# A change to a kernel

A Trainium2 kernel in raw Bass. Each change is traced through the code before it is run; then its result is given, and at the end why.

## The inputs

From the reference program:

~~~python
kernel_name = 'mk_conv_attn_hybrid_d2_conv_nchw768_r4_f5f95c'
~~~

The reference program's inputs, by name, type and shape:

~~~text
x: float32 [8, 192, 16, 16]
L0_conv_conv_w: float32 [192, 220]
L0_conv_conv_b: float32 [192]
L1_attn_wq: float32 [192, 192]
L1_attn_wk: float32 [192, 192]
L1_attn_wv: float32 [192, 192]
L1_ffn_Wg: float32 [8, 192]
L1_ffn_bg: float32 [8]
L1_ffn_W1: float32 [8, 469, 192]
L1_ffn_W2: float32 [8, 469, 192]
L1_ffn_W3: float32 [8, 192, 469]
~~~

## The kernel

This version passes the check below. Parts that the changes do not touch are left out, as marked.

~~~python
from contextlib import ExitStack
import concourse.bass as bass
from concourse import mybir
F32 = mybir.dt.float32
F32R = mybir.dt.float32r
BF16 = mybir.dt.bfloat16
I32 = mybir.dt.int32
U32 = mybir.dt.uint32
ALU = mybir.AluOpType
ACT = mybir.ActivationFunctionType
AX_X = mybir.AxisListType.X
P = 128
IMAGES = 8
SIDE = 16
PIX = SIDE * SIDE
C = 192
CA, CB = P, C - P
HALVES = PIX // P
TILES = IMAGES * HALVES
GROUPS = 32
KERNEL = 7
REACH = KERNEL // 2
NEAR = P + 4 * SIDE
EDGE = REACH * SIDE + REACH
REACHED = 2 * EDGE + 1
TAPS = REACHED + 1
GROW = NEAR + EDGE
SHEAR = GROW + 1
HALF_SPAN = P * SHEAR
# ... lines 30 to 38 stand in the diff
FT = 4
W12 = 2 * FE
W3C = FT * C
STAGE = 2 * W12 + W3C
WALL = 3 * W12 + 2 * W3C
SLOTS = TILES + EXPERTS - 1
PAD = P
REGION = TILES * P + PAD
EMPTY = EXPERTS * REGION
NO_TOKEN = 1 << 20
ROW = C + 4
EPS_NORM = 1e-12
EPS = 1e-5
NEG = -1e30
SM_SCALE = float(C) ** -0.5
AHEAD = 2
# ... lines 55 to 61 stand in the diff
_at = 0
for _n, _w in (("id", P), ("mask", 3 * P), ("wg", 2 * EXPERTS), ("bg", 2 * EXPERTS), ("desc", 2 * EXPERTS), ("base", EXPERTS), ("slot", SLOTS + 1), ("tri", 2 * P)):
    S2[_n] = (_at, _at + _w)
    _at += _w
S2N = _at
def build(nc, x_cm, x_tm, small1, small2, w_all, out):
    xs = nc.dram_tensor("token_rows", (EMPTY + P, ROW), F32).ap()
    near = nc.dram_tensor("near_rows", (IMAGES * IMAGE_SPAN + HALF_SPAN,), F32).ap()
    top = ExitStack()
    with top:
        def sb(name, shape, dt=F32, ctx=top):
            return ctx.enter_context(nc.sbuf_tensor(name, shape, dt))
        def sem(name):
            return top.enter_context(nc.semaphore(name))
        bank = [top.enter_context(nc.psum_tensor(f"bank{i}", [P, 512], F32)) for i in range(8)]
        rows = sb("rows", [P, SLOTS, ROW])
        s2 = sb("small2_sb", [P, S2N])
        stage = sb("stage", [P, 2, STAGE])
        mH = sb("mH", [P, 4 * CA], F32R)
        mL = sb("mL", [P, 2 * CA], F32R)
        vwH = sb("vwH", [P, 2 * C], F32R)
# ... lines 83 to 89 stand in the diff
            return s2[:, S2[name][0]:S2[name][1]]
        ident = c2("id")
        early = ExitStack()
        early.enter_context(nc.sbuf_tensor("early_gap", [P, WALL], F32R))
# ... lines 94 to 105 stand in the diff
        wtap = sb("wtap", [TAPS, C], ctx=early)
        cfH = sb("cfH", [P, 2 * C], F32R, early)
        cfL = sb("cfL", [P, C], F32R, early)
# ... lines 109 to 111 left out
        mv = sb("mv", [P, IMAGES, 2, 2], ctx=early)
        gvar = sb("gvar", [P, IMAGES, 2], ctx=early)
        grs = sb("grs", [P, IMAGES, 2], ctx=early)
# ... lines 115 to 121 stand in the diff
        middle.enter_context(nc.sbuf_tensor("middle_gap", [P, (EXPERTS - 1) * WALL], F32R))
        xn = sb("xn", [P, HALVES, 2 * CA], ctx=middle)
        XH = sb("XH", [P, 2, 2, PIX], F32R, middle)
        XL = sb("XL", [P, 2, 2, PIX], F32R, middle)
        UH = sb("UH", [P, 2, 2, PIX], F32R, middle)
# ... lines 127 to 129 left out
        Pr = sb("probs", [P, 3 * P], ctx=middle)
        PT = sb("probs_t", [P, 3 * P], ctx=middle)
        xn2 = sb("xn2", [P, HALVES, C], ctx=middle)
# ... lines 133 to 143 stand in the diff
        lg = sb("lg", [P, 2, EXPERTS], ctx=middle)
        gmx = sb("gmx", [P, 2], ctx=middle)
        oh = sb("oh", [P, 2, EXPERTS], BF16, middle)
# ... lines 147 to 150 left out
        FH = sb("FH", [P, 2, 2, P], F32R)
        FL = sb("FL", [P, 2, 2, P], F32R)
        gh = sb("gh", [P, 2, FT * P])
        HH = sb("HH", [P, 2, FT, P], F32R)
        HL = sb("HL", [P, 2, FT, P], F32R)
# ... lines 156 to 163 left out
        slot_row = sb("slot_row", [P, SLOTS], I32)
        def on(t, k):
# ... lines 166 to 185 stand in the diff
         exp_ready, pt_ready, pt_copied, o_ready, t2_ready, xn2_ready, t2t_ready, x2_copied, g_ready, oh_ready, pf_ready,
         pos_ready, var_ready, rs_ready, ln_ready, ln1_ready, o_taken, dve2, wall_hi, wall_lo) = (sem(n) for n in (
             "xn_ready", "xt_ready", "xh_ready", "xl_ready", "u_ready", "uh_ready", "ul_ready", "v_ready", "v_copied",
# ... lines 189 to 195 stand in the diff
        out_sent = [sem("out_sent0"), sem("out_sent1")]
        (fx_ready, fxt_ready, fh2_ready, fl2_ready, h1_ready, h_ready, silu_ready, gh_ready, gt_ready, hh_ready, hl_ready, y_ready,
         y_taken, yo_free, dve3) = (sem(n) for n in ("fx_ready", "fxt_ready", "fh2_ready", "fl2_ready", "h1_ready", "h_ready", "silu_ready", "gh_ready",
# ... lines 199 to 201 left out
        def _(sp):
            def load_images(g):
                a, z = GANGS[g]
                sp.dma_start(xcm[:, a:z].rearrange("p b t x -> p b (t x)"), x_cm[a:z].rearrange("b p x -> p b x")).then_inc(cm_in[g], 16)
            conv0, attn0 = S1["cf"][0], S1["wq"][0]
# ... lines 207 to 229 stand in the diff
                to = near[at:at + IMAGE_SPAN].rearrange("(h x) -> h x", h=HALVES)[:, 0:P * GROW].rearrange("h (p c) -> p h c", c=GROW)
                sp.dma_start(to, gram[:, b % 2]).then_inc(near_out[b % 2], 16)
            def taps_from(b):
                if b >= 2:
                    sp.wait_ge(taps_t_ready, b - 1)
                sp.wait_ge(near_out[b % 2], 16 * (b // 2 + 1))
# ... lines 236 to 255 stand in the diff
                    sp.wait_ge(slot_in[par], 16 * k)
                sp.wait_ge(table_ready, 1)
                off = sp.value_load(slot_row[0:1, bass.ds(j, 1)], min_val=0, max_val=EMPTY)
                sp.dma_start(rows[:, bass.ds(j, 1), :].rearrange("p a c -> p (a c)"), xs[bass.ds(off, P), :]).then_inc(slot_in[par], 16)
# ... lines 260 to 264 left out
            load_slot(SLOTS - 1, (SLOTS - 1) % 2, (SLOTS - 1) // 2)
            for par in range(2):
# ... lines 267 to 279 stand in the diff
            nc.gpsimd.memset(rows[:, 0:TILES, C + 3], 0.0).then_inc(filled, 1)
            def group_root(g):
# ... lines 282 to 313 stand in the diff
                for h in range(HALVES):
                    j = 2 * b + h
                    pool.indirect_dma_start(out=xs, out_offset=bass.IndirectOffsetOnAxis(ap=posi[:, j:j + 1].bitcast(U32), axis=0),
                                            in_=rows[:, j], in_offset=None,
                                            bounds_check=EMPTY - 1, oob_is_err=False).then_inc(scattered, 16)
            def token_root(b):
# ... lines 320 to 326 stand in the diff
                pool.wait_ge(wall_hi, e + 1)
                pool.wait_ge(tm_in, 16)
# ... lines 329 to 331 left out
                nc.gpsimd.tensor_tensor(w3[:, :, 1], stage[:, par, 2 * W12:STAGE].rearrange("p (k c) -> p k c", c=C),
                                        w3[:, :, 0].bitcast(F32), ALU.subtract).then_inc(wall_lo, 1)
# ... lines 334 to 357 left out
        def _(sc):
            sc.preload_act_table_set("natural_log_exp_and_others")
            def norm_pixels(b):
                if b >= 2:
                    sc.wait_ge(fl_ready, b - 1)
                for t in range(2):
                    ins = nc.scalar.activation(f32t[:, b % 2, t], xcm[:, b, t], ACT.Identity, scale=grs[:, b, t:t + 1], bias=gnb[:, b, t:t + 1])
                ins.then_inc(f_ready, 1)
            def high_pixels(b):
                sc.wait_ge(f_ready, b + 1)
# ... lines 368 to 409 stand in the diff
                if part == 0:
                    sc.wait_ge(conv_taken, IMAGES)
# ... lines 412 to 421 left out
            def step(t, par, loaded):
# ... lines 423 to 447 left out
                if on(t, 2):
                    sc.wait_ge(t2t_ready, t - 1 + AHEAD)
                    nc.scalar.activation(x2T[:].rearrange("p t x -> p (t x)"), bank[6][:], ACT.Copy).then_inc(x2_copied, 1)
                if loaded is not None:
                    weights_hi(2, t - 1, 1 - par, loaded)
            def norm_image(t):
                sc.wait_ge(xt_ready, t + 1 + AHEAD)
                sc.sem_inc(held, 1)
                for h in range(HALVES):
                    j = 2 * t + (2 + h)
                    src = rows[:, bass.ds(j, 1), 0:C].rearrange("p a c -> p (a c)")
                    nb, rs = (ln1[:, bass.ds(j, 1), k:k + 1].rearrange("p a k -> p (a k)") for k in range(2))
# ... lines 460 to 477 stand in the diff
            for t in range(IMAGES - 1, IMAGES + 3):
                step(t, t % 2, (t - 1) // 2 + 1 if t < IMAGES else None)
# ... lines 480 to 504 left out
        def _(ve):
            steps = [0]
            def link(ins):
                steps[0] += 1
                ins.then_inc(dve, 1)
                ve.wait_ge(dve, steps[0])
            nc.vector.memset(eps_c[:], EPS).then_inc(prep_ready, 1)
            def low_parts(hi, lo, raw, width):
# ... lines 513 to 526 stand in the diff
                nc.vector.tensor_scalar(m[:, :, :, 0], st[:, :, :, 1], -1.0, None, ALU.mult)
                link(nc.vector.tensor_tensor(s, st[:, :, :, 1], st[:, :, :, 1], ALU.mult))
                nc.vector.scalar_tensor_tensor(out=m[:, :, :, 1], in0=st[:, :, :, 2], scalar=2.0 / PIX, in1=s,
                                               op0=ALU.mult, op1=ALU.add).then_inc(gstat_in, 1)
            def group_factors(g):
                a, z = GANGS[g]
                n = z - a
                ve.wait_ge(gstat_ready, g + 1)
                for t in range(2):
                    c0 = 8 * a + 4 * n * t
                    ins = nc.vector.tensor_reduce(mv[:, a:z, t], bank[0][:, c0:c0 + 4 * n].rearrange("p (b e k) -> p b k e", e=2, k=2), AX_X, ALU.add)
                link(ins)
                link(nc.vector.tensor_tensor(gvar[:, a:z], mv[:, a:z, :, 0], mv[:, a:z, :, 0], ALU.mult))
                nc.vector.scalar_tensor_tensor(out=gvar[:, a:z], in0=mv[:, a:z, :, 1], scalar=EPS, in1=gvar[:, a:z],
                                               op0=ALU.add, op1=ALU.subtract).then_inc(gvar_ready, 1)
# ... lines 542 to 600 stand in the diff
            nc.vector.tensor_copy(tri_sb[:], c2("tri"))
            nc.vector.tensor_copy(run[:], c2("base"))
# ... lines 603 to 630 stand in the diff
                    done[0] += 1
                    ins.then_inc(dve2, 1)
                    ve.wait_ge(dve2, LINKS * t + done[0])
                wide = [P, HALVES, EXPERTS]
                if on(t, 2):
                    ve.wait_ge(o_ready, t - 1 + AHEAD)
                    link(nc.vector.reciprocal(rsum[:], ssum[:]))
                if on(t, 0):
# ... lines 639 to 646 stand in the diff
                    nc.vector.tensor_tensor_reduce(out=sc_sb[:, 0:P], in0=bank[3][:, 0:P], in1=c2("mask")[:, 0:P], scale=-SM_SCALE, scalar=-NEG,
                                                   op0=ALU.add, op1=ALU.min, accum_out=nmx[:, 0:1])
                    nc.vector.tensor_tensor_reduce(out=sc_sb[:, P:3 * P], in0=bank[3][:, P:3 * P], in1=c2("mask")[:, P:3 * P], scale=-SM_SCALE,
                                                   scalar=-NEG, op0=ALU.add, op1=ALU.min, accum_out=nmx[:, 1:2]).then_inc(max_ready, 1)
                if on(t, 2):
                    for h in range(HALVES):
                        row = rows[:, bass.ds(2 * t + (h - 4), 1), 0:C].rearrange("p a c -> p (a c)")
                        ins = nc.vector.scalar_tensor_tensor(out=row, in0=bank[5][:, C * h:C * (h + 1)], scalar=rsum[:, h:h + 1], in1=row,
# ... lines 655 to 658 left out
                    for h in range(HALVES):
                        ins = nc.vector.bn_stats(tstat[:, h], rows[:, bass.ds(2 * t + (h - 4), 1), 0:C].rearrange("p a c -> p (a c)"))
# ... lines 661 to 691 left out
                if on(t, 3):
# ... lines 693 to 699 left out
                    nc.vector.tensor_copy(posi[:, bass.ds(2 * t - 6, 2)], pos[:]).then_inc(pos_ready, 1)
                if done[0] < LINKS:
                    ve.sem_inc(dve2, LINKS - done[0])
# ... lines 703 to 710 stand in the diff
            for t in range(IMAGES - 1, IMAGES + 3):
                step(t, t % 2, t <= IMAGES)
# ... lines 713 to 786 left out
        def _(pe):
            gm = c1("gm").rearrange("p (t n) -> p t n", t=2)
            def group_sums(g):
# ... lines 790 to 792 left out
                for m in range(2):
                    c0 = 8 * a + 4 * n * m
                    for t in range(2):
                        mm = nc.tensor.matmul(bank[0][:, c0:c0 + 4 * n], gm[:, t, CA * m:CA * (m + 1)],
                                              mq[:, a:z, t, :, :].rearrange("p b e k -> p b (e k)"), start=(t == 0), stop=(t == 1))
                mm.then_inc(gstat_ready, 1)
            def products(dst, xh_a, xl_a, xh_b, xl_b, y_a, yl_a, y_q, more=False):
                nc.tensor.matmul(dst, xh_a, y_a, start=True, stop=False)
                nc.tensor.matmul(dst, xh_a, yl_a, start=False, stop=False)
# ... lines 802 to 822 stand in the diff
                    pe.wait_ge(conv_taken, b - 1)
                par = b % (LAG + 1)
                for h in range(HALVES):
                    t = slice(P * h, P * (h + 1))
                    dst = bank[6 + b % 2][:, C * h:C * (h + 1)]
                    nc.tensor.matmul(dst, f2[:, par, 0, 0, t], cfH[:, 0:C], start=(h == 0), stop=False)
                    nc.tensor.matmul(dst, f2[:, par, 0, 0, t], cfL[:], start=False, stop=False)
                    nc.tensor.matmul(dst, f2[:, par, 0, 1, t], cfH[:, 0:C], start=False, stop=False)
                    nc.tensor.matmul(dst, f2[:, par, 1, 0, t], cfH[:, C:2 * C], start=False, stop=False)
                    nc.tensor.matmul(dst, f2[:, par, 1, 1, t], cfH[:, C:2 * C], start=False, stop=False)
            def conv_taps(b):
                pe.wait_ge(taps_copied, b + 1)
                for h in range(HALVES):
# ... lines 836 to 848 stand in the diff
                    nc.tensor.matmul(dst, fQ[:, b % 2, q], f2[:, par, 1, 0, p], start=False, stop=False)
                    mm = nc.tensor.matmul(dst, fQ[:, b % 2, q], f2[:, par, 1, 1, p], start=False, stop=True)
                mm.then_inc(gram_ready, 1)
# ... lines 852 to 883 stand in the diff
                pe.sem_inc(s, AHEAD)
            def step(t, par):
                old = 1 - par
                if on(t, 1):
                    pe.wait_ge(ul_ready, t + AHEAD)
                    pe.wait_ge(max_ready, t - 1 + AHEAD)
                    for h in range(HALVES):
                        q, k = slice(P * h, P * (h + 1)), slice(0, P * (h + 1))
                        dst = bank[3][:, P * h:P * h + P * (h + 1)]
# ... lines 893 to 1029 left out
def lay_out(x, conv_w, conv_b, wq, wk, wv, Wg, bg, W1, W2, W3):
# ... lines 1031 to 1044 left out
    gm = (group[:, None] == group[None, :]).astype(f) / (2 * C // GROUPS)
    offs = [(i, i) for i in range(KERNEL)] + [(i, REACH) for i in range(KERNEL)]
    offs += [(i, KERNEL - 1 - i) for i in range(KERNEL)] + [(REACH, i) for i in range(KERNEL)]
    taps, place = np.zeros((P, C), f), np.zeros((P, TAPS), f)
    taps[:len(offs)] = conv_w[:, C:].T
    taps[len(offs)] = conv_b
# ... lines 1051 to 1058 stand in the diff
    assert small1.shape[1] == S1N
    k = np.arange(P)
    causal = np.where(k[None, :] <= k[:, None], 0.0, NEG).astype(f)
# ... lines 1062 to 1065 left out
    s2 = [np.eye(P, dtype=f), mask, a_0b(Wg.T), np.broadcast_to(bg, (P, 2, EXPERTS)), desc, base, slot,
          (k[:, None] < k[None, :]).astype(f), np.ones((P, P), f)]
    small2 = np.concatenate([a.reshape(P, -1) for a in s2], 1)
# ... lines 1069 to 1082 left out
    ins = lay_out(*(np.asarray(a) for a in (x, L0_conv_conv_w, L0_conv_conv_b, L1_attn_wq, L1_attn_wk, L1_attn_wv,
                                            L1_ffn_Wg, L1_ffn_bg, L1_ffn_W1, L1_ffn_W2, L1_ffn_W3)))
# ... lines 1085 to 1094 left out
~~~

## The check

Each version is built for the chip and then run in the instruction-level simulator with its race detector on. The run must end, and the outputs must be finite and agree with the reference within bounds. A version can fail by a data race, a semaphore race, a deadlock, NaN or inf, wrong values, a read of memory that it has not written, or a refusal by the build. The simulator fills memory that was never written with NaN and refuses most reads of bytes that still belong to an earlier tile. The race detector takes semaphore waits and drains, with what follows from them, as order. Queue order serves between TensorE's matmuls and transposes, except in the row-tile case below; on another engine it does not order a compute instruction's write after an earlier compute instruction's read, whatever the distance. It also counts as data races, when nothing orders them, two engines on one PSUM bank and 32-partition quadrant, reads included; two matmuls from different row tiles of one tiling mode into one bank and quadrant; and two Pool instructions in which different Q7 cores both read or both write the same 16 partitions, the cores being counted from each operand's start partition. A wait on an engine's compute instruction covers its earlier compute instructions. Most reads of SBUF or PSUM bytes last written under another tensor's name are refused, padding included.

## Change 1, to the kernel above

~~~diff
--- before.py
+++ after.py
@@ -30,9 +30,8 @@
 IMAGE_SPAN = HALVES * HALF_SPAN
 SKEW = P - (PIX - NEAR) - EDGE
 LAG = 4
-QUARTER = TILES // 4
-GANGS = ((0, 1), (1, 4), (4, 8))
-PADDED = EDGE + PIX + EDGE
+FIRST = 3
+GANGS = ((0, 2), (2, 5), (5, 8))
 EXPERTS = 8
 F = 469
 FE = F + 1
@@ -55,7 +54,7 @@
 S1 = {}
 S2 = {}
 _at = 0
-for _n, _w in (("gm", 4 * CA), ("cf", 2 * C), ("taps", C), ("place", TAPS), ("beside", PIX), ("wq", 4 * CA), ("wk", 4 * CA), ("wv", 2 * C)):
+for _n, _w in (("gm", 4 * CA), ("cf", 2 * C), ("taps", C), ("place", TAPS), ("beside", P), ("wq", 4 * CA), ("wk", 4 * CA), ("wv", 2 * C)):
     S1[_n] = (_at, _at + _w)
     _at += _w
 S1N = _at
@@ -83,7 +82,7 @@
         vwL = sb("vwL", [P, C], F32R)
         tri_sb = sb("tri_sb", [P, 2 * P], BF16)
         eps_c = sb("eps_c", [P, 1])
-        half_c = sb("half_c", [P, HALVES])
+        half_c = sb("half_c", [P, TILES])
         run = sb("run", [P, EXPERTS])
         posi = sb("posi", [P, TILES], I32)
         def c2(name):
@@ -94,12 +93,11 @@
         xcm = sb("xcm", [P, IMAGES, 2, PIX], ctx=early)
         s1 = sb("small1_sb", [P, S1N], ctx=early)
         f32t = sb("f32t", [P, 2, 2, PIX], ctx=early)
+        diag = sb("diag", [P, LAG, HALVES, P], ctx=early)
         f2 = sb("f2", [P, LAG + 1, 2, 2, PIX], F32R, early)
         fQ = sb("fQ", [P, 2, PIX], F32R, early)
-        rnh = sb("rnh", [P, 2, PIX], ctx=early)
-        norm_row = sb("norm_row", [1, 2, PADDED], ctx=early)
-        rnm = sb("rnm", [P, 2, PIX], ctx=early)
-        diag = sb("diag", [P, LAG, HALVES, P], ctx=early)
+        spread = sb("spread", [P, 2, HALVES, P], ctx=early)
+        rnb = sb("rnb", [P, 2, PIX], ctx=early)
         gram = sb("gram", [P, 2, HALVES, GROW], ctx=early)
         taps = sb("taps_sb", [P, 2, HALVES, TAPS], ctx=early)
         tapsT = sb("taps_t", [TAPS, 2, PIX], ctx=early)
@@ -115,7 +113,6 @@
         gnb = sb("gnb", [P, IMAGES, 2], ctx=early)
         ssq = sb("ssq", [P, TILES], ctx=early)
         rn = sb("rn", [P, TILES], ctx=early)
-        root = sb("root", [P, TILES], ctx=early)
         emptyt = sb("emptyt", [P, ROW], ctx=early)
         early.close()
         middle = ExitStack()
@@ -133,11 +130,9 @@
         x2T = sb("x2T", [P, 2, PIX], ctx=middle)
         tstat = sb("tstat", [P, TILES, 6], ctx=middle)
         ln1 = sb("ln1", [P, TILES, 2], ctx=middle)
+        ln1v = sb("ln1v", [P, TILES], ctx=middle)
         ln2 = sb("ln2", [P, HALVES, 2], ctx=middle)
         lnv = sb("lnv", [P, HALVES], ctx=middle)
-        newt = sb("newt", [P, 2, TILES], ctx=middle)
-        logs = sb("logs", [P, TILES], ctx=middle)
-        guess = sb("guess", [P, TILES], ctx=middle)
         rsum = sb("rsum", [P, 2], ctx=middle)
         nmx = sb("nmx", [P, 2], ctx=middle)
         ssum = sb("ssum", [P, 2], ctx=middle)
@@ -166,20 +161,18 @@
             return not isinstance(t, int) or 0 <= t - k < IMAGES
         def c1(name):
             return s1[:, S1[name][0]:S1[name][1]]
-        small1_in, small2_in, tm_in = sem("small1_in"), sem("small2_in"), sem("tm_in")
+        small1_in, ident_in, small2_in, tm_in = sem("small1_in"), sem("ident_in"), sem("small2_in"), sem("tm_in")
         cm_in = [sem(f"cm_in{g}") for g in range(len(GANGS))]
         stage_in = [sem("stage_in0"), sem("stage_in1")]
         empty_out = sem("empty_out")
         near_out = [sem("near_out0"), sem("near_out1")]
         taps_in = [sem("taps_in0"), sem("taps_in1")]
-        rnh_in = [sem("rnh_in0"), sem("rnh_in1")]
         dve = sem("dve_step")
         prep_ready, m_ready, m_split, wsplit_hi, small_split = sem("prep_ready"), sem("m_ready"), sem("m_split"), sem("wsplit_hi"), sem("small_split")
         gstat_in, gstat_ready, gvar_ready, gstd_ready, gnorm_ready = sem("gstat_in"), sem("gstat_ready"), sem("gvar_ready"), sem("gstd_ready"), sem("gnorm_ready")
-        f_ready, fh_ready, fl_ready, fq_ready = sem("f_ready"), sem("fh_ready"), sem("fl_ready"), sem("fq_ready")
+        f_ready, fh_ready, fl_ready, fqh_ready, fql_ready = sem("f_ready"), sem("fh_ready"), sem("fl_ready"), sem("fqh_ready"), sem("fql_ready")
         conv_ready, conv_taken, gram_ready, gram_taken = sem("conv_ready"), sem("conv_taken"), sem("gram_ready"), sem("gram_taken")
-        ssq_ready, ssq_kept, rn_ready, masked = sem("ssq_ready"), sem("ssq_kept"), sem("rn_ready"), sem("masked")
-        rnt_ready, row_ready = sem("rnt_ready"), sem("row_ready")
+        ssq_ready, ssq_kept, rn_ready, spread_ready, rnb_ready, rnb_copied = sem("ssq_ready"), sem("ssq_kept"), sem("rn_ready"), sem("spread_ready"), sem("rnb_ready"), sem("rnb_copied")
         taps_t_ready, taps_copied, wtap_ready, wtap_copied = sem("taps_t_ready"), sem("taps_copied"), sem("wtap_ready"), sem("wtap_copied")
         filled, empty_ready = sem("filled"), sem("empty_ready")
         (xn_ready, xt_ready, xh_ready, xl_ready, u_ready, uh_ready, ul_ready, v_ready, v_copied, s_ready, max_ready,
@@ -189,7 +182,7 @@
              "s_ready", "max_ready", "exp_ready", "pt_ready", "pt_copied", "o_ready", "t2_ready", "xn2_ready", "t2t_ready",
              "x2_copied", "g_ready", "oh_ready", "pf_ready", "pos_ready", "var_ready", "rs_ready", "ln_ready", "ln1_ready", "o_taken", "dve2", "wall_hi", "wall_lo"))
         group_in, attn_in, attn_split = sem("group_in"), sem("attn_in"), sem("attn_split")
-        ln1_var, ln1_log, ln1_guess = sem("ln1_var"), sem("ln1_log"), sem("ln1_guess")
+        ln1_sums, ln1_var, ln1_kept, ln1_root = sem("ln1_sums"), sem("ln1_var"), sem("ln1_kept"), sem("ln1_root")
         held, wall_q = sem("held"), sem("wall_q")
         scattered, table_ready = sem("scattered"), sem("table_ready")
         slot_in = [sem("slot_in0"), sem("slot_in1")]
@@ -207,23 +200,14 @@
             load_images(0)
             sp.dma_start(s1[:, 0:conv0], small1[:, 0:conv0]).then_inc(group_in, 16)
             load_images(1)
-            sp.dma_start(s2[:], small2).then_inc(small2_in, 16)
+            sp.dma_start(s2[:, 0:P], small2[:, 0:P]).then_inc(ident_in, 16)
+            sp.dma_start(s1[:, conv0:attn0], small1[:, conv0:attn0]).then_inc(small1_in, 16)
             load_images(2)
-            sp.dma_start(s1[:, conv0:attn0], small1[:, conv0:attn0]).then_inc(small1_in, 16)
             sp.dma_start(rows[:, 0:TILES, 0:C], x_tm).then_inc(tm_in, 16)
             sp.dma_start(s1[:, attn0:S1N], small1[:, attn0:S1N]).then_inc(attn_in, 16)
-            sp.wait_ge(empty_ready, 1)
-            for e in range(EXPERTS + 1):
-                sp.dma_start(xs[REGION * e:REGION * e + P, :], emptyt[:]).then_inc(empty_out, 16)
+            sp.dma_start(s2[:, P:S2N], small2[:, P:S2N]).then_inc(small2_in, 16)
             def weights_in(e):
                 sp.dma_start(stage[:, e % 2], w_all[e]).then_inc(stage_in[e % 2], 16)
-            def norms_from(b):
-                sp.wait_ge(row_ready, b + 1)
-                if b >= 2:
-                    sp.wait_ge(masked, b - 1)
-                row = norm_row[:, b % 2]
-                window = bass.AP(tensor=row.tensor, offset=row.offset, ap=[row.ap[0], [1, REACHED], [1, PIX]])
-                sp.dma_start(rnh[0:REACHED, b % 2], window).then_inc(rnh_in[b % 2], 16)
             def gram_to(b):
                 sp.wait_ge(gram_taken, b + 1)
                 at = IMAGE_SPAN * b
@@ -236,20 +220,21 @@
                 at = IMAGE_SPAN * b
                 of = near[at:at + HALVES * (HALF_SPAN + SKEW)].rearrange("(h x) -> h x", h=HALVES)[:, 0:HALF_SPAN].rearrange("h (p c) -> p h c", c=SHEAR)
                 sp.dma_start(taps[:, b % 2, :, 0:REACHED], of[:, :, 0:REACHED]).then_inc(taps_in[b % 2], 16)
-            for b in range(IMAGES + 1):
-                if b:
-                    taps_from(b - 1)
-                if b < IMAGES:
-                    norms_from(b)
-                    gram_to(b)
-                if b < 2:
-                    weights_in(b)
+            for b in range(IMAGES):
+                gram_to(b)
+                taps_from(b)
+                if b == 0:
+                    sp.wait_ge(empty_ready, 1)
+                    heads = bass.AP(tensor=xs.tensor, offset=0, ap=[[ROW, P], [REGION * ROW, EXPERTS + 1], [1, ROW]])
+                    sp.dma_start(heads, emptyt[:].rearrange("p (a c) -> p a c", a=1).to_broadcast([P, EXPERTS + 1, ROW])).then_inc(empty_out, 16)
+            weights_in(0)
+            weights_in(1)
             for e in range(2, EXPERTS):
                 sp.wait_ge(wall_lo, e - 1)
                 sp.wait_ge(wall_q, e - 1)
                 weights_in(e)
             sp.wait_ge(scattered, 16 * TILES)
-            sp.wait_ge(empty_out, 16 * (EXPERTS + 1))
+            sp.wait_ge(empty_out, 16)
             sp.wait_ge(table_ready, 1)
             def load_slot(j, par, k):
                 if k is not None:
@@ -267,13 +252,10 @@
                 sp.wait_ge(out_sent[par], 16 * ((SLOTS + 1 - par) // 2))
         @block.gpsimd
         def _(pool):
-            nc.gpsimd.memset(root[:], -0.5).then_inc(filled, 1)
-            nc.gpsimd.memset(half_c[:], -0.5).then_inc(prep_ready, 1)
+            nc.gpsimd.memset(half_c[:], -0.5).then_inc(filled, 1)
             nc.gpsimd.memset(emptyt[:], 0.0).then_inc(filled, 1)
             nc.gpsimd.memset(gram[:].rearrange("p b h c -> p (b h c)"), 0.0).then_inc(filled, 1)
             nc.gpsimd.memset(taps[:].rearrange("p b h c -> p (b h c)"), 1.0).then_inc(filled, 1)
-            nc.gpsimd.memset(rnm[:].rearrange("p b x -> p (b x)"), 1.0).then_inc(filled, 1)
-            nc.gpsimd.memset(norm_row[:].rearrange("p b x -> p (b x)"), 0.0).then_inc(filled, 1)
             pool.wait_ge(filled, 2)
             nc.gpsimd.iota(emptyt[:, C + 2:C + 3].bitcast(I32), pattern=[[0, 1]], base=NO_TOKEN, channel_multiplier=0).then_inc(empty_ready, 1)
             nc.gpsimd.iota(rows[:, 0:TILES, C + 2].bitcast(I32), pattern=[[P, TILES]], base=0, channel_multiplier=1).then_inc(filled, 1)
@@ -282,32 +264,43 @@
                 a, z = GANGS[g]
                 pool.wait_ge(gvar_ready, g + 1)
                 r = grs[:, a:z].rearrange("p b t -> p (b t)")
-                nc.gpsimd.tensor_tensor(r, gvar[:, a:z].rearrange("p b t -> p (b t)"), root[:, 2 * a:2 * z], ALU.pow).then_inc(gstd_ready, 1)
+                nc.gpsimd.tensor_tensor(r, gvar[:, a:z].rearrange("p b t -> p (b t)"), half_c[:, 0:2 * (z - a)], ALU.pow).then_inc(gstd_ready, 1)
                 pool.wait_ge(gstd_ready, g + 1)
                 nc.gpsimd.tensor_tensor(gnb[:, a:z], mv[:, a:z, :, 0], grs[:, a:z], ALU.mult).then_inc(gnorm_ready, 1)
             def pixel_root(b):
                 at = slice(HALVES * b, HALVES * (b + 1))
-                pool.wait_ge(ssq_ready, b + 1)
-                nc.gpsimd.tensor_scalar(ssq[:, at], ssq[:, at], EPS_NORM * EPS_NORM, None, ALU.max).then_inc(ssq_kept, 1)
                 pool.wait_ge(ssq_kept, b + 1)
-                nc.gpsimd.tensor_tensor(rn[:, at], ssq[:, at], root[:, at], ALU.pow).then_inc(rn_ready, 1)
-            def mask_norms(b):
-                pool.wait_ge(rnh_in[b % 2], 16 * (b // 2 + 1))
-                pool.wait_ge(small1_in, 16)
+                nc.gpsimd.tensor_tensor(rn[:, at], ssq[:, at], half_c[:, 0:HALVES], ALU.pow).then_inc(rn_ready, 1)
+            def spread_norms(b):
+                pool.wait_ge(rn_ready, b + 1)
                 if b >= 2:
-                    pool.wait_ge(taps_copied, b - 1)
-                nc.gpsimd.tensor_tensor(rnm[0:REACHED, b % 2], rnh[0:REACHED, b % 2], c1("beside")[0:REACHED], ALU.mult).then_inc(masked, 1)
+                    pool.wait_ge(rnb_ready, b - 1)
+                wide = [P, HALVES, P]
+                nc.gpsimd.tensor_tensor(spread[:, b % 2], ident.rearrange("p (a q) -> p a q", a=1).to_broadcast(wide),
+                                        rn[:, HALVES * b:HALVES * (b + 1)].rearrange("p (h a) -> p h a", a=1).to_broadcast(wide),
+                                        ALU.mult).then_inc(spread_ready, 1)
+            def token_factors(lo, hi, n):
+                pool.wait_ge(ln1_var, hi // HALVES)
+                m, y = ln1[:, lo:hi, 0], ln1[:, lo:hi, 1]
+                nc.gpsimd.tensor_scalar(m, m, -1.0, None, ALU.mult)
+                nc.gpsimd.tensor_scalar(ln1v[:, lo:hi], y, EPS, None, ALU.add).then_inc(ln1_kept, 1)
+                pool.wait_ge(ln1_kept, n)
+                nc.gpsimd.tensor_tensor(y, ln1v[:, lo:hi], half_c[:, 0:hi - lo], ALU.pow).then_inc(ln1_root, 1)
+                pool.wait_ge(ln1_root, n)
+                nc.gpsimd.tensor_tensor(m, m, y, ALU.mult).then_inc(ln1_ready, 1)
             group_root(0)
             group_root(1)
-            for i in range(1, IMAGES + 3):
-                if i == 3:
+            for b in range(IMAGES):
+                pixel_root(b)
+                if b == 0:
+                    pool.wait_ge(ident_in, 16)
+                spread_norms(b)
+                if b == 1:
                     group_root(2)
-                if i <= IMAGES:
-                    pixel_root(i - 1)
-                if i >= 3:
-                    mask_norms(i - 3)
+            token_factors(0, HALVES * FIRST, 1)
+            token_factors(HALVES * FIRST, TILES, 2)
             pool.wait_ge(conv_taken, IMAGES)
-            pool.wait_ge(empty_out, 16 * (EXPERTS + 1))
+            pool.wait_ge(empty_out, 16)
             def scatter_tokens(b):
                 pool.wait_ge(pos_ready, b + 1 + AHEAD)
                 pool.wait_ge(t2_ready, b + 1 + AHEAD)
@@ -320,7 +313,7 @@
                 pool.wait_ge(var_ready, b + 1 + AHEAD)
                 nc.gpsimd.tensor_scalar(lnv[:], ln2[:, :, 1], EPS, None, ALU.add).then_inc(ln_ready, 1)
                 pool.wait_ge(ln_ready, b + 1)
-                nc.gpsimd.tensor_tensor(ln2[:, :, 1], lnv[:], half_c[:], ALU.pow).then_inc(rs_ready, 1)
+                nc.gpsimd.tensor_tensor(ln2[:, :, 1], lnv[:], half_c[:, 0:HALVES], ALU.pow).then_inc(rs_ready, 1)
                 pool.wait_ge(rs_ready, b + 1 + AHEAD)
                 nc.gpsimd.tensor_copy(rows[:, HALVES * b:HALVES * (b + 1), C:C + 2], ln2[:]).then_inc(t2_ready, 1)
             def weights_lo(e, par):
@@ -368,42 +361,40 @@
                 if b > LAG:
                     sc.wait_ge(conv_ready, b - LAG)
                 nc.scalar.activation(f2[:, b % (LAG + 1), :, 0], f32t[:, b % 2], ACT.Copy).then_inc(fh_ready, 1)
-            def take_gram(b):
-                sc.wait_ge(gram_ready, b + 1)
-                sc.wait_ge(rn_ready, b + 1)
-                sc.wait_ge(filled, 3)
                 if b >= 2:
-                    sc.wait_ge(near_out[b % 2], 16 * (b // 2))
-                for h in range(HALVES):
-                    j, c0 = HALVES * b + h, EDGE * (1 - h)
-                    ins = nc.scalar.activation(gram[:, b % 2, h, c0:c0 + NEAR], bank[4 + b % 2][:, NEAR * h:NEAR * (h + 1)], ACT.Copy, scale=rn[:, j:j + 1])
-                ins.then_inc(gram_taken, 1)
-            def take_row(b):
-                sc.wait_ge(rnt_ready, b + 1)
-                sc.wait_ge(filled, 6)
+                    sc.wait_ge(gram_ready, b - 1)
+                nc.scalar.activation(fQ[0:CB, b % 2], f32t[0:CB, b % 2, 1], ACT.Copy).then_inc(fqh_ready, 1)
+            def copy_norms(b):
+                sc.wait_ge(rnb_ready, b + 1)
                 if b >= 2:
-                    sc.wait_ge(rnh_in[b % 2], 16 * (b // 2))
-                c0 = PIX * (b % 2)
-                nc.scalar.activation(norm_row[:, b % 2, EDGE:EDGE + PIX], bank[2][0:1, c0:c0 + PIX], ACT.Copy).then_inc(row_ready, 1)
-            for i in range(IMAGES + 2):
-                if i >= 2:
-                    take_row(i - 2)
-                    take_gram(i - 2)
+                    sc.wait_ge(gram_taken, b - 1)
+                nc.scalar.activation(rnb[:, b % 2], bank[2][:, PIX * (b % 2):PIX * (b % 2 + 1)], ACT.Copy).then_inc(rnb_copied, 1)
+            def copy_taps(b):
+                sc.wait_ge(taps_t_ready, b + 1)
+                if b >= 2:
+                    sc.wait_ge(conv_ready, b - 1)
+                nc.scalar.activation(tapsT[:, b % 2], bank[5][0:TAPS, 0:PIX], ACT.Copy).then_inc(taps_copied, 1)
+            for i in range(IMAGES + LAG):
                 if i < IMAGES:
                     if i in (a for a, _ in GANGS):
                         sc.wait_ge(gnorm_ready, [a for a, _ in GANGS].index(i) + 1)
                     norm_pixels(i)
                     high_pixels(i)
+                if 2 <= i < IMAGES + 2:
+                    copy_norms(i - 2)
+                if i >= LAG:
+                    copy_taps(i - LAG)
                 if i == 1:
                     sc.wait_ge(small1_in, 16)
                     nc.scalar.activation(cfH[:], c1("cf"), ACT.Copy).then_inc(wsplit_hi, 1)
                     sc.wait_ge(wtap_ready, 1)
-                    nc.scalar.activation(wtap[:], bank[1][0:TAPS, 0:C], ACT.Copy).then_inc(wtap_copied, 1)
-            sc.wait_ge(m_ready, 1)
-            nc.scalar.activation(mH[:], bank[0][:], ACT.Copy).then_inc(m_split, 1)
-            sc.wait_ge(attn_in, 16)
-            nc.scalar.activation(vwH[:], c1("wv"), ACT.Copy).then_inc(m_split, 1)
-            sc.wait_ge(empty_out, 16 * (EXPERTS + 1))
+                    nc.scalar.activation(wtap[:], bank[0][0:TAPS, C:2 * C], ACT.Copy).then_inc(wtap_copied, 1)
+                if i == IMAGES + 1:
+                    sc.wait_ge(attn_in, 16)
+                    nc.scalar.activation(vwH[:], c1("wv"), ACT.Copy).then_inc(m_split, 1)
+                    sc.wait_ge(m_ready, 1)
+                    nc.scalar.activation(mH[:], bank[1][:], ACT.Copy).then_inc(m_split, 1)
+            sc.wait_ge(empty_out, 16)
             for s in (xn_ready, xh_ready, exp_ready, x2_copied, uh_ready, pt_copied, v_copied):
                 sc.sem_inc(s, AHEAD)
             def weights_hi(part, e, par, loaded):
@@ -460,18 +451,10 @@
                     nc.scalar.activation(xn[:, h, 0:C], src, ACT.Identity, scale=rs, bias=nb)
                     ins = nc.scalar.activation(xn[:, h, C:2 * CA], src[:, CA:C], ACT.Identity, scale=rs, bias=nb)
                 ins.then_inc(xn_ready, 1)
-            def guess_factors(lo, hi, n):
-                sc.wait_ge(ln1_var, n)
-                nc.scalar.activation(logs[:, lo:hi], ln1[:, lo:hi, 1], ACT.Ln, bias=eps_c[:, 0:1]).then_inc(ln1_log, 1)
-                sc.wait_ge(ln1_log, n)
-                nc.scalar.activation(guess[:, lo:hi], logs[:, lo:hi], ACT.Exp, scale=-0.5).then_inc(ln1_guess, 1)
-            guess_factors(0, QUARTER, 1)
             sc.wait_ge(ln1_ready, 1)
             norm_image(-1)
             for t in range(3):
                 step(t, t % 2, (t - 1) // 2 + 1 if t else None)
-                if t == 0:
-                    guess_factors(QUARTER, TILES, 2)
             with sc.Fori(1, IMAGES // 2 - 1) as i:
                 for u in range(2):
                     step(2 * i + (u + 1), 1 - u, i + 1)
@@ -513,14 +496,13 @@
                 nc.vector.tensor_tensor(lo[:], raw[:, 0:width], hi[:, 0:width].bitcast(F32), ALU.subtract)
                 return nc.vector.tensor_tensor(hi[CB:P, width:2 * width], raw[CB:P, width:2 * width],
                                                hi[CB:P, width:2 * width].bitcast(F32), ALU.subtract)
-            def image_stats(g, a, z):
+            def moments(g):
+                a, z = GANGS[g]
                 ve.wait_ge(cm_in[g], 16)
                 for b in range(a, z):
                     for t in range(2):
                         ins = nc.vector.bn_stats(gst[:, b, t], xcm[:, b, t])
-                return ins
-            def moments(g):
-                a, z = GANGS[g]
+                link(ins)
                 st = gst[:, a:z].rearrange("p b t (e k) -> p (b t) e k", k=3)
                 m = mq[:, a:z].rearrange("p b t e k -> p (b t) e k")
                 s = msq[:, a:z].rearrange("p b t e -> p (b t) e")
@@ -542,59 +524,82 @@
             def split_pixels(b):
                 par = b % (LAG + 1)
                 ve.wait_ge(fh_ready, b + 1)
+                nc.vector.tensor_tensor(f2[:, par, :, 1], f32t[:, b % 2], f2[:, par, :, 0].bitcast(F32), ALU.subtract).then_inc(fl_ready, 1)
                 if b >= 2:
                     ve.wait_ge(gram_ready, b - 1)
-                nc.vector.tensor_tensor(f2[:, par, :, 1], f32t[:, b % 2], f2[:, par, :, 0].bitcast(F32), ALU.subtract).then_inc(fl_ready, 1)
-                nc.vector.tensor_copy(fQ[0:CB, b % 2], f2[0:CB, par, 1, 0].bitcast(F32))
                 ve.wait_ge(fl_ready, b + 1)
-                nc.vector.tensor_copy(fQ[CB:P, b % 2], f2[CB:P, par, 1, 1].bitcast(F32)).then_inc(fq_ready, 1)
+                nc.vector.tensor_copy(fQ[CB:P, b % 2], f2[CB:P, par, 1, 1].bitcast(F32)).then_inc(fql_ready, 1)
             def pixel_squares(b):
                 ve.wait_ge(gram_ready, b + 1)
-                ve.wait_ge(small2_in, 16)
+                ve.wait_ge(ident_in, 16)
                 for h in range(HALVES):
                     c0 = NEAR * h + (NEAR - P) * h
-                    ins = nc.vector.tensor_tensor_reduce(out=diag[:, b % LAG, h], in0=bank[4 + b % 2][:, c0:c0 + P], in1=ident, scale=1.0, scalar=0.0,
+                    ins = nc.vector.tensor_tensor_reduce(out=diag[:, b % LAG, h], in0=bank[3 + b % 2][:, c0:c0 + P], in1=ident, scale=1.0, scalar=0.0,
                                                          op0=ALU.mult, op1=ALU.add, accum_out=ssq[:, HALVES * b + h:HALVES * b + h + 1])
                 ins.then_inc(ssq_ready, 1)
-            def scale_taps(b):
-                ve.wait_ge(taps_t_ready, b + 1)
-                ve.wait_ge(masked, b + 1)
+                ve.wait_ge(ssq_ready, b + 1)
+                at = slice(HALVES * b, HALVES * (b + 1))
+                nc.vector.tensor_scalar(ssq[:, at], ssq[:, at], EPS_NORM * EPS_NORM, None, ALU.max).then_inc(ssq_kept, 1)
+            def take_gram(b):
+                ve.wait_ge(rnb_copied, b + 1)
+                ve.wait_ge(rn_ready, b + 1)
+                ve.wait_ge(filled, 3)
                 if b >= 2:
-                    ve.wait_ge(conv_ready, b - 1)
-                nc.vector.tensor_tensor(tapsT[:, b % 2], bank[3][0:TAPS, 0:PIX], rnm[0:TAPS, b % 2], ALU.mult).then_inc(taps_copied, 1)
+                    ve.wait_ge(near_out[b % 2], 16 * (b // 2))
+                for h in range(HALVES):
+                    c0, q0 = EDGE * (1 - h), (PIX - NEAR) * h
+                    ins = nc.vector.scalar_tensor_tensor(out=gram[:, b % 2, h, c0:c0 + NEAR], in0=bank[3 + b % 2][:, NEAR * h:NEAR * (h + 1)],
+                                                         scalar=rn[:, HALVES * b + h:HALVES * b + h + 1], in1=rnb[:, b % 2, q0:q0 + NEAR],
+                                                         op0=ALU.mult, op1=ALU.mult)
+                ins.then_inc(gram_taken, 1)
             def take_conv(b):
                 ve.wait_ge(conv_ready, b + 1)
                 ve.wait_ge(tm_in, 16)
                 dst = rows[:, HALVES * b:HALVES * (b + 1), 0:C]
                 nc.vector.tensor_tensor(dst, bank[6 + b % 2][:, 0:HALVES * C].rearrange("p (h c) -> p h c", c=C), dst, ALU.add).then_inc(conv_taken, 1)
-            link(image_stats(0, *GANGS[0]))
+            def token_stats(b):
+                ve.wait_ge(conv_taken, b + 1)
+                for j in range(HALVES * b, HALVES * (b + 1)):
+                    ins = nc.vector.bn_stats(tstat[:, j], rows[:, j, 0:C])
+                ins.then_inc(ln1_sums, 1)
+                ve.wait_ge(ln1_sums, b + 1)
+                for j in range(HALVES * b, HALVES * (b + 1)):
+                    ins = nc.vector.bn_aggr(ln1[:, j], tstat[:, j])
+                ins.then_inc(ln1_var, 1)
             moments(0)
             group_factors(0)
-            link(image_stats(1, *GANGS[1]))
             moments(1)
-            group_factors(1)
             for i in range(IMAGES + LAG + 1):
+                if i < IMAGES:
+                    split_pixels(i)
+                if i == 0:
+                    group_factors(1)
+                if 1 <= i <= IMAGES:
+                    pixel_squares(i - 1)
+                if 2 <= i < IMAGES + 2:
+                    take_gram(i - 2)
+                if i == 1:
+                    moments(2)
+                if i == 2:
+                    group_factors(2)
+                if i == LAG - 1:
+                    ve.wait_ge(small1_in, 16)
+                    ve.wait_ge(wsplit_hi, 1)
+                    low_parts(cfH, cfL, c1("cf"), C).then_inc(small_split, 1)
                 if i > LAG:
                     take_conv(i - LAG - 1)
-                if 1 <= i <= IMAGES:
-                    pixel_squares(i - 1)
-                if LAG <= i < IMAGES + LAG:
-                    scale_taps(i - LAG)
-                if i < IMAGES:
-                    split_pixels(i)
-                if i in (0, 1):
-                    link(image_stats(2, GANGS[2][0] + 2 * i, GANGS[2][0] + 2 * i + 2))
-                if i == 1:
-                    moments(2)
-                    ve.wait_ge(wsplit_hi, 1)
-                    low_parts(cfH, cfL, c1("cf"), C).then_inc(small_split, 1)
-                if i == 2:
-                    group_factors(2)
+                if i == IMAGES:
+                    for b in range(FIRST):
+                        token_stats(b)
+                if i == IMAGES + 2:
+                    ve.wait_ge(m_split, 2)
+                    low_parts(vwH, vwL, c1("wv"), C)
+                    low_parts(mH, mL, bank[1], 2 * CA).then_inc(attn_split, 1)
                 if i == IMAGES + 1:
-                    ve.wait_ge(m_split, 2)
-                    low_parts(mH, mL, bank[0], 2 * CA)
-                    low_parts(vwH, vwL, c1("wv"), C).then_inc(attn_split, 1)
-            ve.wait_ge(empty_out, 16 * (EXPERTS + 1))
+                    token_stats(FIRST)
+                if i > IMAGES:
+                    token_stats(i - LAG - 1)
+            ve.wait_ge(empty_out, 16)
             for s in (var_ready, o_taken, xn2_ready, xl_ready, max_ready, ul_ready, oh_ready, pos_ready):
                 ve.sem_inc(s, AHEAD)
             ve.wait_ge(small2_in, 16)
@@ -603,28 +608,6 @@
             LINKS = 14
             def hold():
                 ve.sem_inc(held, 1)
-            def newton(link, x, y, to, t):
-                link(nc.vector.tensor_tensor(t, y, y, ALU.mult))
-                link(nc.vector.scalar_tensor_tensor(out=t, in0=t, scalar=-0.5, in1=x, op0=ALU.mult, op1=ALU.mult))
-                return nc.vector.scalar_tensor_tensor(out=to, in0=t, scalar=1.5, in1=y, op0=ALU.add, op1=ALU.mult)
-            def token_stats(lo, hi):
-                for j in range(lo, hi):
-                    ins = nc.vector.bn_stats(tstat[:, j], rows[:, j, 0:C])
-                link(ins)
-                for j in range(lo, hi):
-                    ins = nc.vector.bn_aggr(ln1[:, j], tstat[:, j])
-                ins.then_inc(ln1_var, 1)
-            def token_factors(lo, hi, n):
-                x, t, y = newt[:, 0, lo:hi], newt[:, 1, lo:hi], ln1[:, lo:hi, 1]
-                ve.wait_ge(ln1_var, n)
-                link(nc.vector.tensor_scalar(x, y, EPS, None, ALU.add))
-                ve.wait_ge(ln1_guess, n)
-                link(newton(link, x, guess[:, lo:hi], y, t))
-                nc.vector.scalar_tensor_tensor(out=ln1[:, lo:hi, 0], in0=ln1[:, lo:hi, 0], scalar=-1.0, in1=y,
-                                               op0=ALU.mult, op1=ALU.mult).then_inc(ln1_ready, 1)
-            ve.wait_ge(conv_taken, IMAGES)
-            token_stats(0, QUARTER)
-            token_factors(0, QUARTER, 1)
             def step(t, par, weights=True):
                 done = [0]
                 def link(ins):
@@ -639,8 +622,6 @@
                     ve.wait_ge(xh_ready, t + 1 + AHEAD)
                     nc.vector.tensor_tensor(XL[:, par].rearrange("p t x -> p (t x)"), bank[0][:],
                                             XH[:, par].rearrange("p t x -> p (t x)").bitcast(F32), ALU.subtract).then_inc(xl_ready, 1)
-                if isinstance(t, int) and t == 0:
-                    token_stats(QUARTER, TILES)
                 if on(t, 1):
                     ve.wait_ge(s_ready, t + AHEAD)
                     hold()
@@ -703,8 +684,6 @@
                 assert done[0] <= LINKS
             for t in range(3):
                 step(t, t % 2, t > 1)
-                if t == 0:
-                    token_factors(QUARTER, TILES, 2)
             with ve.Fori(1, IMAGES // 2 - 1) as i:
                 for u in range(2):
                     step(2 * i + (u + 1), 1 - u)
@@ -802,21 +781,20 @@
                 nc.tensor.matmul(dst, xl_a, y_a, start=False, stop=False)
                 nc.tensor.matmul(dst, xh_b, y_q, start=False, stop=False)
                 return nc.tensor.matmul(dst, xl_b, y_q, start=False, stop=not more)
-            def norm_rows(b):
-                pe.wait_ge(rn_ready, b + 1)
-                if b:
-                    pe.wait_ge(row_ready, b)
-                for h in range(HALVES):
-                    j, c0 = HALVES * b + h, PIX * (b % 2) + P * h
-                    mm = nc.tensor.matmul(bank[2][:, c0:c0 + P], rn[:, j:j + 1].to_broadcast([P, P]), ident, start=True, stop=True)
-                mm.then_inc(rnt_ready, 1)
+            def near_norms(b):
+                pe.wait_ge(spread_ready, b + 1)
+                pe.wait_ge(small1_in, 16)
+                if b >= 2:
+                    pe.wait_ge(rnb_copied, b - 1)
+                c0 = PIX * (b % 2)
+                nc.tensor.matmul(bank[2][:, c0:c0 + PIX], c1("beside"), spread[:, b % 2].rearrange("p h q -> p (h q)"), start=True, stop=True).then_inc(rnb_ready, 1)
             def turn_taps(b):
                 pe.wait_ge(taps_in[b % 2], 16 * (b // 2 + 1))
                 pe.wait_ge(filled, 4)
                 if b:
                     pe.wait_ge(taps_copied, b)
                 for h in range(HALVES):
-                    mm = nc.tensor.transpose(bank[3][0:TAPS, P * h:P * (h + 1)], taps[:, b % 2, h], ident)
+                    mm = nc.tensor.transpose(bank[5][0:TAPS, P * h:P * (h + 1)], taps[:, b % 2, h], ident)
                 mm.then_inc(taps_t_ready, 1)
             def conv(b):
                 if b >= 2:
@@ -836,13 +814,14 @@
                     mm = nc.tensor.matmul(bank[6 + b % 2][:, C * h:C * (h + 1)], tapsT[:, b % 2, P * h:P * (h + 1)], wtap[:], start=False, stop=(h == HALVES - 1))
                 mm.then_inc(conv_ready, 1)
             def near_gram(b):
-                pe.wait_ge(fq_ready, b + 1)
+                pe.wait_ge(fqh_ready, b + 1)
+                pe.wait_ge(fql_ready, b + 1)
                 if b >= 2:
                     pe.wait_ge(gram_taken, b - 1)
                 par = b % (LAG + 1)
                 for h in range(HALVES):
                     q, p = slice(P * h, P * (h + 1)), slice((PIX - NEAR) * h, (PIX - NEAR) * h + NEAR)
-                    dst = bank[4 + b % 2][:, NEAR * h:NEAR * (h + 1)]
+                    dst = bank[3 + b % 2][:, NEAR * h:NEAR * (h + 1)]
                     nc.tensor.matmul(dst, f2[:, par, 0, 0, q], f2[:, par, 0, 0, p], start=True, stop=False)
                     nc.tensor.matmul(dst, f2[:, par, 0, 0, q], f2[:, par, 0, 1, p], start=False, stop=False)
                     nc.tensor.matmul(dst, f2[:, par, 0, 1, q], f2[:, par, 0, 0, p], start=False, stop=False)
@@ -852,32 +831,31 @@
             pe.wait_ge(group_in, 16)
             group_sums(0)
             group_sums(1)
+            pe.wait_ge(small1_in, 16)
+            nc.tensor.matmul(bank[0][0:TAPS, C:2 * C], c1("place"), c1("taps"), start=True, stop=True).then_inc(wtap_ready, 1)
             for i in range(1, IMAGES + LAG):
-                if i == 2:
-                    pe.wait_ge(small2_in, 16)
-                if 2 <= i < IMAGES + 2:
-                    norm_rows(i - 2)
                 if i <= IMAGES:
                     near_gram(i - 1)
-                if i == 1:
-                    pe.wait_ge(small1_in, 16)
-                    nc.tensor.matmul(bank[1][0:TAPS, 0:C], c1("place"), c1("taps"), start=True, stop=True).then_inc(wtap_ready, 1)
                 if i == 2:
                     group_sums(2)
-                if i >= LAG:
-                    if i == LAG:
-                        pe.wait_ge(small_split, 1)
-                        pe.wait_ge(wtap_copied, 1)
-                    turn_taps(i - LAG)
-                    conv(i - LAG)
-                    conv_taps(i - LAG)
                 if i == IMAGES:
                     pe.wait_ge(attn_in, 16)
                     wq, wk = (c1(n).rearrange("p (t n) -> p t n", t=2) for n in ("wq", "wk"))
                     for m in range(2):
                         for t in range(2):
-                            mm = nc.tensor.matmul(bank[0][:, 2 * CA * m:2 * CA * (m + 1)], wq[:, t, CA * m:CA * (m + 1)], wk[:, t, :], start=(t == 0), stop=(t == 1))
+                            mm = nc.tensor.matmul(bank[1][:, 2 * CA * m:2 * CA * (m + 1)], wq[:, t, CA * m:CA * (m + 1)], wk[:, t, :], start=(t == 0), stop=(t == 1))
                     mm.then_inc(m_ready, 1)
+                if 2 <= i < IMAGES + 2:
+                    near_norms(i - 2)
+                if i >= LAG:
+                    if i == LAG:
+                        pe.wait_ge(ident_in, 16)
+                        pe.wait_ge(small_split, 1)
+                    turn_taps(i - LAG)
+                    conv(i - LAG)
+                    if i == LAG:
+                        pe.wait_ge(wtap_copied, 1)
+                    conv_taps(i - LAG)
             pe.wait_ge(attn_split, 1)
             pe.wait_ge(conv_taken, IMAGES)
             for s in (xt_ready, u_ready, v_ready, s_ready, pt_ready, o_ready, t2t_ready, g_ready, pf_ready):
@@ -1051,8 +1029,8 @@
     for n, (r, cx) in enumerate(offs):
         place[n, (r - REACH) * SIDE + cx - REACH + EDGE] = 1
     place[len(offs), REACHED] = 1
-    far = np.arange(PIX)[None, :] + np.arange(P)[:, None] - EDGE
-    beside = (np.abs(far % SIDE - np.arange(PIX)[None, :] % SIDE) <= REACH).astype(f)
+    px = np.arange(P) % SIDE
+    beside = (np.abs(px[:, None] - px[None, :]) <= REACH).astype(f)
     s1 = [a_b0(cols_a_bb(gm)), a_bb(conv_w[:, :C].T), taps, place, beside,
           a_b0(cols_a_bb(wq.T)), a_bb(cols_a_bb(wk.T)), a_bb(wv)]
     small1 = np.concatenate([a.reshape(P, -1) for a in s1], 1)
~~~

### Trace

1. Hunks in order.
 - Constants: GANGS becomes (0,2),(2,5),(5,8); FIRST=3 is added; QUARTER and PADDED go.
 - S1: "beside" narrows from PIX to P columns.
 - Buffers: half_c is [P, TILES]. diag moves. spread and rnb are added, ln1v is added. rnh, norm_row, rnm, root, newt, logs and guess go.
 - Semaphores: ident_in, fqh_ready, fql_ready, spread_ready, rnb_ready, rnb_copied, ln1_sums, ln1_kept and ln1_root arrive. rnh_in, masked, rnt_ready, row_ready, fq_ready, ln1_log and ln1_guess go.
 - SP: ident is loaded apart from the rest of s2. One DMA fills the nine heads, so empty_out needs 16.
 - Pool: root becomes half_c; spread_norms and token_factors are added.
 - ScalarE: writes half of fQ, copies rnb from bank 2 and tapsT from bank 5. wtap now comes from bank 0 columns 192:384, and mH from bank 1.
 - VectorE: take_gram moves here, gram banks become 3 and 4, and token_stats runs per image.
 - TensorE: near_norms goes into bank 2, taps into bank 5, wtap into bank 0, wq·wk into bank 1.
 - Host: beside is now 128×128.

2. Head DMA. `ap=[[ROW, P], [REGION * ROW, EXPERTS + 1], [1, ROW]]` reaches row REGION*8+127 = EMPTY+127, and xs has EMPTY+P rows, so it is in bounds. Each element is named once, and a broadcast source is allowed. The waits are `empty_out, 16` in all four places. The counts agree.

3. half_c. Its memset increments filled; `pool.wait_ge(filled, 2)` comes before group_root, and the second increment is emptyt's on the same engine, or other earlier Pool memsets, which a wait covers. Widths used are 2*(z-a) ≤ 6, HALVES = 2, 6 and 10, all at most 16. prep_ready loses one increment; no wait on it is printed, so nothing further can be said of it.

4. f32t on ScalarE. Does norm_pixels(b) overwrite f32t[:, b%2] while the new fQ copy of b-2 is still reading? Its `fl_ready, b - 1` covers VectorE's read and the fh copy only. However, high_pixels(b-1) executed `sc.wait_ge(f_ready, b)`, which is met by norm_pixels(b-1), issued after fQ(b-2). A wait on that instruction covers the earlier one, so for b=2 f_ready≥2 orders fQ(0) before the write. No race here.

5. fQ and f2. The upper half of fQ waits gram_ready ≥ b-1 on VectorE, the lower half the same on ScalarE, and near_gram waits both fqh_ready and fql_ready. f2 slot b%5 was last read by conv(b-5), and `conv_ready, b - LAG` is b-4, so conv(b-5) has finished.

6. Banks 3 and 4. near_gram(b) waits gram_taken ≥ b-1, so take_gram(b-2) has read. take_gram(b) follows pixel_squares(b) on the same engine. Bank 2 holds two halves for even and odd b: near_norms(b) waits only rnb_copied ≥ b-1. For b=1 there is no wait on rnb_copied at all, so PE may write bank 2 columns 256:512 while ScalarE runs copy_norms(0) reading bank 2 columns 0:256. Is there another order? near_norms(1) waits spread_ready ≥ 2; before it at i=3 PE runs near_gram(2), which waits gram_taken≥1, and take_gram(0) waits rnb_copied ≥ 1. So copy_norms(0) is done. For general b, near_gram(b+1) at i=b+2 waits gram_taken ≥ b, hence rnb_copied ≥ b, up to b+1 = 7. For b=7, i=9, near_gram is no longer issued (i ≤ 8), and near_norms(7) waits only rnb_copied ≥ 6. turn_taps(5) there waits come later. Earlier at i=8, turn_taps(4) needs taps_in for image 4, which gives gram 4 only. So copy_norms(6), reading bank 2, against near_norms(7), writing bank 2: spread_ready ≥ 8 comes through pixel_root(7) from ssq_kept 8, i.e. pixel_squares(7) at VectorE i=8. take_gram(6) is issued after it in the same trip, so it does not order. That pair looks unordered: a bank 2 conflict on all quadrants.

7. Bank 0, wtap. PE issues group_sums(1), then
`pe.wait_ge(small1_in, 16)` and `nc.tensor.matmul(bank[0][0:TAPS, C:2 * C], ...)`. TAPS = 104, so all four quadrants of bank 0 are written. VectorE's group_factors(1) issues `tensor_reduce(mv..., bank[0][:, c0:c0 + 4 * n]...)` after `ve.wait_ge(gstat_ready, g + 1)`, i.e. ≥ 2, which group_sums(1) raises. Does anything put the wtap matmul before or after that reduce? small1_in is raised by an SP DMA that waits for nothing from VectorE. The gstat_ready increment sits on group_sums(1), before the wtap matmul, so it does not cover it. VectorE reaches group_factors(1) through split_pixels(0), which waits on fh_ready 1 and fl_ready 1 from ScalarE and itself; ScalarE waits wtap_ready only at i == 1, after trip 0. No edge exists either way. The columns differ (16:40 against 192:384), but one bank and quadrant is enough: the Trainium skill's PSUM page says a TensorE write with another engine's access to the same bank and quadrant collides even at disjoint columns. Before the change, wtap went to bank 1.

8. More on bank 0. ScalarE's wtap copy at i == 1 reads bank 0 after wtap_ready; group_factors(1) on VectorE reads the same bank, and reads against reads count. Then group_sums(2) on PE at i == 2 writes bank 0, while wtap_copied is waited for only at i == LAG. near_gram(1) before it needs fqh_ready 2, which ScalarE raises before the wtap copy. Thus these pairs are not ordered by those lines either. The group_sums body's waits are left out, but they cannot order the printed wtap matmul against the later VectorE reduce.

9. Could group_factors(0) also clash with group_sums(1)? moments(1) needs the link after group_factors(0)'s reduce; lines 790 to 792 presumably hold the PE wait and are not printed. The finding in step 7 does not depend on them.

10. Remaining places. Bank 5: turn_taps(b) waits taps_copied ≥ b, so copy_taps(b-1) has read. Bank 1: mH and low_parts read it after m_ready and m_split. ln1 on Pool waits ln1_var ≥ 3 and 8, and token_stats runs images 0 to 7 in order (0,1,2 at i=8, then 3 and 4 at i=9, then on). token_stats(4) at i=9 uses take_conv(4), issued in that trip. ident is waited for by ident_in on VectorE, Pool and PE. No cycle of waits was seen: ScalarE's copy_norms(0) at i=2 needs only image 0's squares, taken at VectorE i=1.

11. Weighing. The certain one is the wtap matmul in bank 0 against group_factors(1), with no semaphore path on any schedule; the ScalarE copy against the same reduce, and near_norms(7) against copy_norms(6), are further pairs. Data values would likely be right in the simulator, so the race detector is what should object first. The forecast is a PSUM bank data race.

Verdict before the run: it fails with a data race (chance of passing: 6 in 100).

### Result

The version failed with a data race.

~~~text
PsumBankConflict: PSUM bank conflict (core 0): DVE READ(bank0) and the earlier PE WRITE(bank0) both use PSUM bank 0, partitions 0-31, and nothing orders them: the earlier instruction is PE instruction #9 and engine DVE is only synchronized with PE instructions through #8.
Prior Instruction I-2242 :  PE Matmult wait:S[small1_in]>=16 out=[dt.float32@bank0_set+192:[[512, 104], [1, 192]]] in=[dt.float32@small1_sb_set+896:[[2728, 128], [1, 192]], dt.float32@small1_sb_set+1088:[[2728, 128], [1, 104]]] start_tensor_calc=True stop_tensor_calc=True tile_size=(128, 128) tile_position=(0, 0)  update:S[wtap_ready]++1
Current Instruction I-1173 : DVE TensorReduce wait:S[gstat_ready]>=2 out=[dt.float32@mv_set+8:[[32, 128], [4, 3], [1, 2]]] in=[dt.float32@bank0_set+16:[[512, 128], [4, 3], [1, 2], [2, 2]]] op=AluOpType.add axis=AxisListType.X 
~~~

## Trying a fix

Step 7 found this fault: PE #9 is the wtap matmul, writing `bank0` from column 192; DVE's TensorReduce needs `gstat_ready` 2, which covers PE only through #8. Bank 1 frees the matmul and step 8's ScalarE copy. Step 6's like gap, `near_norms(7)` against `copy_norms(6)`, is mended too.

~~~diff
--- before.py
+++ after.py
@@ -389,5 +389,5 @@
                     nc.scalar.activation(cfH[:], c1("cf"), ACT.Copy).then_inc(wsplit_hi, 1)
                     sc.wait_ge(wtap_ready, 1)
-                    nc.scalar.activation(wtap[:], bank[0][0:TAPS, C:2 * C], ACT.Copy).then_inc(wtap_copied, 1)
+                    nc.scalar.activation(wtap[:], bank[1][0:TAPS, 0:C], ACT.Copy).then_inc(wtap_copied, 1)
                 if i == IMAGES + 1:
                     sc.wait_ge(attn_in, 16)
@@ -785,6 +785,6 @@
                 pe.wait_ge(spread_ready, b + 1)
                 pe.wait_ge(small1_in, 16)
-                if b >= 2:
-                    pe.wait_ge(rnb_copied, b - 1)
+                if b:
+                    pe.wait_ge(rnb_copied, b)
                 c0 = PIX * (b % 2)
                 nc.tensor.matmul(bank[2][:, c0:c0 + PIX], c1("beside"), spread[:, b % 2].rearrange("p h q -> p (h q)"), start=True, stop=True).then_inc(rnb_ready, 1)
@@ -833,5 +833,5 @@
             group_sums(1)
             pe.wait_ge(small1_in, 16)
-            nc.tensor.matmul(bank[0][0:TAPS, C:2 * C], c1("place"), c1("taps"), start=True, stop=True).then_inc(wtap_ready, 1)
+            nc.tensor.matmul(bank[1][0:TAPS, 0:C], c1("place"), c1("taps"), start=True, stop=True).then_inc(wtap_ready, 1)
             for i in range(1, IMAGES + LAG):
                 if i <= IMAGES:
~~~

Bank 1 is idle until the wq·wk matmuls at `i == IMAGES`, and PE waits `wtap_copied` at `i == LAG`, so the copy has ended by then. `rnb_copied` at least `b` orders each reuse of bank 2. For `b = 7` it needs `copy_norms(6)`, whose own input is `near_norms(6)`, one PE trip earlier, so no cycle arises. No space changes. A left-out wait on `prep_ready`, or another hidden race, is the remaining risk; passing is likely. Chance of passing: 83 in 100.

The patched version passed the check.

The pass confirms that moving the tap matmul and its copy to bank 1 cures the fault; it was not run on a chip. Only wtap's place in bank 0 is given up. The cause's "Step 6's like gap" is false: `conv_taps(4)` already waits for `taps_copied` 5, raised after `copy_norms(6)`, before PE reaches `near_norms(7)`, and for `b` from 1 to 6 step 6's chain through `gram_taken` already gives `rnb_copied` at least `b`. So the stronger `rnb_copied` wait adds no order. The forecast's worry over `prep_ready` rests on left-out lines.

## Why change 1 failed

The deciding rule, in the check and on the Trainium skill's PSUM page, is that two engines on one bank and quadrant must be ordered, whatever the addresses. Before the change the tap matmul had bank 1, apart from the group sums.

A chip is exposed too: the page measures a TensorE write against a VectorE read at disjoint columns as PSUM_COLLISION when they overlap in time, and says that colliding reads mostly get wrong data.

The trace in hindsight. Step 7 decided it, with the matmul, the reduce and the missing edge. Step 10 is false where it says copy_norms(0) "needs only image 0's squares": `near_norms(0)` also waits for `small1_in`, and on PE it follows `near_gram(1)` and `group_sums(2)`, so images beyond 0 gate it; there is still no cycle in the printed lines. Step 6 is false where it finds `near_norms(7)` and `copy_norms(6)` unordered in bank 2, and step 11 repeats it: at PE's i=8 `conv_taps(4)` waits for `taps_copied` 5, which ScalarE's `copy_taps(4)` raises after `copy_norms(6)` in the same trip, and `near_norms(7)` comes at i=9. Step 8's pairs on bank 0 go with wtap's move to bank 1 in the patched version. Step 9 rested on left-out lines, as it said, and the verdict did not need them.

To carry over. When a one-off matmul is moved into a PSUM bank that another engine still reads or writes in the same quadrants, check that a semaphore wait, or what follows from one, orders it against each such access, since an increment on an earlier matmul does not cover it and disjoint columns do not help.
